# A change to a kernel

A Trainium2 kernel in Tile for eight cores. Each change is traced through the code before it is run; then its result is given, and at the end why.

## The reference

~~~python
import numpy as np
import jax
import jax.numpy as jnp
def _softmax(x, axis=-1):
    return jax.nn.softmax(x, axis=axis)
def _gelu(x):
    return jax.nn.gelu(x, approximate=True)
def _silu(x):
    return jax.nn.silu(x)
def _sigmoid(x):
    return jax.nn.sigmoid(x)
def _layernorm(x, axis=-1, eps=1e-05):
    m = jnp.mean(x, axis=axis, keepdims=True)
    v = jnp.var(x, axis=axis, keepdims=True)
    return (x - m) / jnp.sqrt(v + eps)
def _scatter_add(tgt, idx, src, axis=0):
    return tgt.at[idx].add(src)
def _segment_sum(src, seg, n):
    return jax.ops.segment_sum(src, seg, n)
kernel_name = 'mk_adj_resnorm_d1_adj_r2_d9d0b1'
def setup_float32(seed: int=0):
    np.random.seed(seed)
    _w = jnp.asarray
    def _rec_inputs():
        import jax
        import jax.numpy as jnp
        _gk = jax.random.key(0)
        x = -0.0005207 + 1.001 * jax.random.normal(jax.random.fold_in(_gk, 1), (8192, 128), jnp.float32)
        _a = jax.random.bernoulli(jax.random.fold_in(_gk, 2), 0.000488281, (8192, 8192))
        _a = jnp.logical_or(_a, jnp.swapaxes(_a, -1, -2))
        _a = jnp.logical_or(_a, jnp.eye(8192, dtype=bool))
        _af = _a.astype(jnp.float32)
        adj = _af
        return (x, adj)
    x, adj = _rec_inputs()
    def _L0_gnn_setup():
        import jax, jax.numpy as jnp
        import numpy as np
        NEG_INF = -9000000000000000.0
        NEG_SLOPE = 0.2
        key = jax.random.key(0)
        k1, k2, k3, k4 = jax.random.split(key, 4)
        N, d_in, d_out = (4096, 128, 128)
        x = jax.random.normal(k1, (N, d_in), dtype=jnp.float32)
        adj = jax.random.randint(k2, (N, N), 0, 2).astype(jnp.float32)
        W = jax.random.normal(k3, (d_in, d_out), dtype=jnp.float32) * (1.0 / np.sqrt(d_in))
        a = jax.random.normal(k4, (2 * d_out,), dtype=jnp.float32) * (1.0 / np.sqrt(2 * d_out))
        return {'x': x, 'adj': adj, 'W': W, 'a': a}
    _L0_gnn_all = _L0_gnn_setup()
    _L0_gnn_in = {k: v for k, v in _L0_gnn_all.items() if k in ('W', 'a')}
    del _L0_gnn_all
    return {'x': x, 'adj': adj, 'L0_gnn_W': _L0_gnn_in['W'], 'L0_gnn_a': _L0_gnn_in['a']}
def reference_float32(x, adj, L0_gnn_W, L0_gnn_a):
    import jax
    import jax.numpy as jnp
    def _L0_gnn_ref(x, adj, W, a):
        import jax, jax.numpy as jnp
        import numpy as np
        NEG_INF = -9000000000000000.0
        NEG_SLOPE = 0.2
        d_out = W.shape[1]
        Wh = x @ W
        e_src = Wh @ a[:d_out]
        e_dst = Wh @ a[d_out:]
        e = jax.nn.leaky_relu(e_src[:, None] + e_dst[None, :], NEG_SLOPE)
        N = Wh.shape[0]
        mask = (adj > 0) | jnp.eye(N, dtype=bool)
        e = jnp.where(mask, e, NEG_INF)
        alpha = jax.nn.softmax(e, axis=1)
        h = alpha @ Wh
        return h
    x = _layernorm(x + _L0_gnn_ref(x, adj, L0_gnn_W, L0_gnn_a), axis=-1)
    return x
_drawn_inputs = setup_float32
def setup_float32(seed=0):
    import zlib
    import numpy as np
    out = dict(_drawn_inputs(seed))
    spreads = {}
    factors = {}
    for name, (base, spread) in spreads.items():
        noise = np.random.default_rng([zlib.crc32(name.encode()), seed]).standard_normal(out[name].shape)
        drawn = base * np.exp(spread * noise) if base else spread * noise
        out[name] = jnp.asarray(drawn.astype(out[name].dtype))
    for name, factor in factors.items():
        out[name] = (out[name] * factor).astype(out[name].dtype)
    return out
def setup_inputs():
    return {k: jnp.asarray(v).astype(jnp.bfloat16) for k, v in setup_float32(0).items()}
def reference(**inputs):
    out = reference_float32(**{k: v.astype(jnp.float32) for k, v in inputs.items()})
    return jax.tree.map(lambda v: v.astype(jnp.bfloat16), out)
~~~

## The kernel

This version passes the check below.

~~~python
from concourse import bass, mybir
from concourse.libnrt import PhysicalAddress, get_dma_mask_from_physical, logical_to_physical_core_id
BF = mybir.dt.bfloat16
F32 = mybir.dt.float32
Alu = mybir.AluOpType
Act = mybir.ActivationFunctionType
AX = mybir.AxisListType
ENG = mybir.EngineType
D = 128
R = 1024
RT = R // 128
U = 32
NP = 4
PC = 2
NO = RT // PC
LIM = 40.0
LOGK = -40.0
TCLIP = 100.0
SMIN = -LIM - 0.625
def input_shard_spec():
    return {"adj": (("core_a", "core_b", "hbm"), None), "x": (("core_a", "core_b", "hbm"), None)}
def kernel(tc, ins, outs):
    nc = tc.nc
    x, adj, W, a = ins["x"], ins["adj"], ins["L0_gnn_W"], ins["L0_gnn_a"]
    out = outs[0]
    SYNC = mybir.DependencyInfo(mybir.DependencyClass.Sync, mybir.DependencyReason.DATA)
    LAG = 4
    order, nb = [], 0
    for c in range(16):
        order.append((0, c))
        if c not in (4, 7, 10, 13):
            order.append((1, nb))
            nb += 1
    order += [(1, c) for c in range(nb, 16)]
    batches = [[u, u + 1] for u in range(0, 32, 2)]
    POOL_UNITS = {1, 4, 6, 9, 11, 14, 16, 18, 21, 23, 25}
    NBUF = 13
    with (
        tc.sbuf_pool(name="const", bufs=1) as cp,
        tc.sbuf_pool(name="adjp", bufs=NBUF) as ap_,
        tc.sbuf_pool(name="work", bufs=3) as wp,
        tc.psum_pool(name="psum", bufs=1) as pp,
        tc.manual_schedule(),
    ):
        def const(name, shape, dtype=F32):
            return cp.tile(shape, dtype, name=name)
        x_own = const("x_own", [128, RT, D], BF)
        w_sb = const("w_sb", [128, D], BF)
        a_sb = const("a_sb", [128, 2, D], BF)
        ident = const("ident", [128, 128], BF)
        ident_f = const("ident_f", [128, 128])
        zero = const("zero", [128, 512], BF)
        eps = const("eps", [128, 1])
        ones = const("ones", [128, 1], BF)
        smin = const("smin", [128, 2])
        logk = const("logk", [128, 1])
        prod = const("prod", [128, 2, D])
        wa = const("wa", [128, 2])
        wa4 = const("wa4", [128, 4], BF)
        wlo = const("wlo", [128, 2])
        wsb = const("wsb", [128, 2, 128], BF)
        wmean = const("wmean", [128, 1])
        wc = const("wc", [128, D], BF)
        xT = [const(f"xT{al}", [128, 2, 64, 4], BF) for al in range(2)]
        xTn = [xT[n // 4][:].rearrange("d h q t -> d (h q t)")[:, n % 4 * 128:n % 4 * 128 + 128] for n in range(RT)]
        xTo = [xT[al][:].rearrange("d h q t -> d t (h q)") for al in range(2)]
        xw_own = [const(f"xw_own{k}", [128, 2, D], BF) for k in range(NP)]
        xw = const("xw", [128, NP, 8, 2, D], BF)
        c_own = const("c_own", [128, RT])
        bt = const("bt", [128, 8, 2, RT])
        b_col, tcol = bt[:, :, 0, :], bt[:, :, 1, :]
        bt_own = const("bt_own", [128, 2, RT])
        bo, t_own = bt_own[:, 0, :], bt_own[:, 1, :]
        s_own = const("s_own", [128, RT])
        ts0 = const("ts0", [128, RT, 4])
        rb = const("rb", [128, 2, 2, 256], BF)
        adjd = const("adjd", [128, RT], BF)
        ro = const("ro", [128, RT])
        wo = const("wo", [128, RT])
        nod = const("nod", [128, RT])
        dfix = const("dfix", [128, RT])
        dg = const("dg", [128, RT, 128], BF)
        rec = const("rec", [128, D + 1])
        every = const("every", [128, 8, RT, D], BF)
        y_all = const("y_all", [128, RT, D], BF)
        xc = const("xc", [128, RT, D])
        xs = const("xs", [128, RT])
        xm = const("xm", [128, RT])
        zs = const("zs", [128, RT, 2, 64])
        v = const("v", [128, RT, D])
        s_cl = [zs[:, 0:4].rearrange("p t h q -> p (t h q)"), v[:, 0:4].rearrange("p t d -> p (t d)")]
        vj = const("vj", [128, PC, D], BF)
        ss = const("ss", [128, RT])
        tclip = const("tclip", [128, RT])
        sq = const("sq", [128, 8, RT])
        okp = const("okp", [128, 1])
        okb = const("okb", [128, 1], BF)
        cnt = const("cnt", [1, 1], mybir.dt.int32)
        rstd = const("rstd", [128, RT])
        rs = const("rs", [128, RT])
        nc.sync.dma_start(out=x_own[:].rearrange("p (a t) d -> p a t d", a=2), in_=x[:, :].rearrange("(a p t) d -> p a t d", a=2, t=4))
        nc.scalar.dma_start(out=w_sb[:], in_=W[:, :])
        nc.sync.dma_start(out=a_sb[:], in_=a[:].rearrange("(o k d) -> o k d", o=1, k=2).to_broadcast([128, 2, D]))
        adj_v = adj[:, :].rearrange("(a p t) (r k j) -> p a t k r j", a=2, t=4, r=8, k=NP)
        adj_t = []
        def load_adj(after=None, part=None):
            u = len(adj_t) - (part == 1)
            if part != 1:
                adj_t.append(ap_.tile([128, 4, 2, 256], BF, name="at"))
            at = adj_t[u]
            al, c = order[u]
            k, r = c // 4, c % 4 * 2
            i = slice(0, 2) if part is None else slice(part, part + 1)
            ld = nc.sync.dma_start(out=at[:, :, i], in_=adj_v[:, al, :, k, r:r + 2, :][:, :, i])
            if after is not None:
                tc.add_manual_dep(ld.ins, after.ins.name, SYNC, reason="behind the exchange")
        for _ in range(2):
            load_adj()
        load_adj(part=0)
        pid = nc.sync.partition_id()
        nc.gpsimd.memset(ident[:], 1.0)
        nc.gpsimd.affine_select(out=ident[:], in_=ident[:], pattern=[[-1, 128]], compare_op=Alu.is_equal,
                                fill=0.0, base=0, channel_multiplier=1)
        nc.vector.memset(zero[:], 0.0)
        nc.vector.memset(logk[:], LOGK)
        nc.vector.memset(smin[:, 0:1], -SMIN)
        nc.vector.memset(smin[:, 1:2], LOGK - 0.8 * SMIN)
        nc.vector.memset(eps[:], 1e-5)
        nc.vector.memset(ones[:], 1.0)
        nc.vector.tensor_copy(ident_f[:], ident[:])
        y_every = nc.dram_tensor("y_every", [128, 8, RT * D], BF)
        ccm = tc.collective(replica_groups=[list(range(8))], shared_outs=[bt[:], xw[:], every[:], y_every[:]], sems=2 + NP + NO)
        cc = ccm.__enter__()
        PT = [pp.tile([128, 2, 1024], BF, name=f"pt{i}") for i in range(3)]
        def pt_bf(i):
            return PT[i % 3][:].rearrange("p h (e t q) -> p h e t q", e=4, t=4)
        def pt_f32(i):
            return PT[i % 3][:].bitcast(F32)
        zT = [pp.tile([128, 512], F32, name=f"zT{al}") for al in range(2)]
        sc = zT[1][:, 256:256 + RT * 4].rearrange("p (n k) -> p n k", k=4)
        for _ in range(6):
            nc.tensor.matmul(zT[1][:, :], zero[:, 0:128], zero[:], start=True, stop=True)
        nc.vector.tensor_tensor(prod[:], a_sb[:], w_sb[:].rearrange("p (o d) -> p o d", o=1).to_broadcast([128, 2, D]),
                                Alu.mult)
        nc.vector.tensor_reduce(out=wa[:], in_=prod[:], axis=AX.X, op=Alu.add)
        ptx = [PT[h][:].rearrange("p a (k r) -> p a k r", r=128) for h in range(2)]
        for h in range(2):
            for k in range(4):
                nc.tensor.transpose(ptx[h][:, 0, k, :], x_own[:, h * 4 + k, :], ident[:])
        nc.scalar.activation(vj[:, 0, :], w_sb[:], Act.Copy, accum_out=wmean[:])
        nc.vector.tensor_copy(xTo[0], ptx[0][:, 0, 0:4])
        nc.scalar.copy(xTo[1], ptx[1][:, 0, 0:4])
        nc.gpsimd.tensor_copy(wa4[:, 0:2], wa[:])
        nc.gpsimd.tensor_tensor(wlo[:], wa[:], wa4[:, 0:2], Alu.subtract)
        nc.gpsimd.tensor_copy(wa4[:, 2:4], wlo[:])
        nc.scalar.mul(wmean[:], wmean[:], -1.0 / D)
        nc.scalar.activation(wc[:], w_sb[:], Act.Identity, bias=wmean[:])
        for n in range(RT):
            nc.tensor.matmul(sc[:, n, :], xTn[n], wa4[:], start=True, stop=True)
        for k in range(2):
            nc.vector.tensor_scalar(wsb[:, k, :], zero[:, 0:128], wa4[:, 2 * k:2 * k + 1], None, Alu.add)
        nc.vector.tensor_copy(ts0[:], sc)
        t_inst = nc.vector.tensor_tensor(t_own, ts0[:, :, 1], ts0[:, :, 3], Alu.add)
        nc.vector.tensor_scalar(tclip[:], t_own, TCLIP, -TCLIP, Alu.min, Alu.max)
        nc.scalar.activation(bo, tclip[:], Act.Exp, bias=logk[:], scale=0.8)
        nc.scalar.activation(c_own[:], tclip[:], Act.Exp, scale=0.2)
        pw = pt_f32(0).rearrange("p a (n d) -> p a n d", d=D)
        sbc = [zT[0][:], pt_f32(2)[:, 0, :]]
        def pw_of(n):
            return zT[1][:, n * 128:(n + 1) * 128] if n < 2 else pw[:, n // 4, n % 4, :]
        def mm_xw(n):
            nc.tensor.matmul(pw_of(n), xTn[n], wc[:], start=True, stop=True)
        mm_xw(0)
        mm_xw(1)
        for al in range(2):
            for h in range(2):
                for k in range(2):
                    nc.tensor.matmul(sbc[al][:, h * 256:(h + 1) * 256], wsb[:, k, :],
                                     xT[al][:, h].rearrange("d q t -> d t q"),
                                     start=k == 0, stop=k == 1)
        for n in range(2, RT):
            mm_xw(n)
        def evac_xw(k, engine):
            c = c_own[:, 2 * k:2 * k + 2]
            if k == 1:
                pass
            elif engine is nc.vector:
                nc.vector.tensor_copy(xw_own[k][:, :, D - 1], c)
            else:
                nc.scalar.copy(xw_own[k][:, :, D - 1], c)
            for e in range(2):
                n = 2 * k + e
                src, dst = pw_of(n)[:, 0:D - 1], xw_own[k][:, e, 0:D - 1]
                if engine is nc.vector:
                    last = nc.vector.tensor_scalar(dst, src, c[:, e:e + 1], None, Alu.mult)
                else:
                    last = nc.scalar.activation(dst, src, Act.Copy, scale=c[:, e:e + 1])
            return last
        nc.scalar.activation(s_cl[0], sbc[0], Act.Relu, bias=smin[:, 0:1])
        e_inst = evac_xw(0, nc.vector)
        nc.vector.tensor_scalar(s_cl[1], sbc[1], SMIN, None, Alu.max)
        inc = cc.remote_dma_broadcast_einops(
            bt[:].rearrange("p r i n -> p r (i n)"), bt_own[:].rearrange("p i n -> p (i n)"), remote_sem=cc.sems[0],
            repeat="R p f -> S p R f")
        def send_xw(k):
            inc = cc.remote_dma_broadcast_einops(
                xw[:, k].rearrange("p r e d -> p r (e d)"), xw_own[k][:].rearrange("p n d -> p (n d)"),
                remote_sem=cc.sems[1 + k], repeat="R p f -> S p R f")
            cc.wait_inc(cc.sems[1 + k], inc, acquire=[xw[:, k]])
        send_xw(0)
        cc.wait_inc(cc.sems[0], inc, acquire=[bt[:]])
        for al in range(2):
            rba = rb[:, al].rearrange("p h f -> p (h f)")
            nc.scalar.activation(rba, s_cl[al], Act.Exp, bias=(smin[:, 1:2], logk[:])[al], scale=-0.8)
        for k in range(1, NP):
            evac_xw(k, nc.scalar)
        nc.gpsimd.tensor_copy(rec[:, 0:D - 1], ident_f[:, 0:D - 1])
        nc.gpsimd.tensor_scalar(rec[:, D - 1:D], ident_f[:, D - 1:D], 1.0, None, Alu.subtract)
        nc.gpsimd.tensor_copy(rec[:, D:D + 1], ident_f[:, D - 1:D])
        def scores():
            nc.vector.tensor_tensor(s_own[:], ts0[:, :, 0], ts0[:, :, 2], Alu.add)
            nc.vector.tensor_scalar(wo[:], s_own[:], SMIN, None, Alu.max)
        def diagonal():
            nc.vector.tensor_scalar(nod[:], adjd[:], 0.0, None, Alu.is_le)
            nc.vector.tensor_tensor(wo[:], bo, ro[:], Alu.max)
            nc.vector.tensor_tensor(dfix[:], wo[:], nod[:], Alu.mult)
        def in_range():
            nc.vector.tensor_tensor(sq[:], tcol, tcol, Alu.mult)
            nc.vector.tensor_scalar(sq[:], sq[:], LIM * LIM, None, Alu.is_le)
            nc.vector.tensor_reduce(out=okp[:], in_=sq[:], axis=AX.XY, op=Alu.min)
            nc.vector.tensor_copy(okb[:], okp[:])
        def diag_matrix(n):
            nc.scalar.activation(dg[:, n, :], ident[:], Act.Copy, scale=dfix[:, n:n + 1])
        def row_sum(t):
            nc.scalar.activation(xc[:, t, :], x_own[:, t, :], Act.Copy, accum_out=xs[:, t:t + 1])
        def center(t):
            nc.scalar.activation(xc[:, t, :], x_own[:, t, :], Act.Identity, bias=xm[:, t:t + 1])
        vjobs = {2: scores, 6: diagonal, 12: in_range}
        sjobs = {3: [lambda: [row_sum(t) for t in range(3)]],
                 4: [lambda: nc.scalar.activation(ro[:], wo[:], Act.Exp, bias=logk[:], scale=-0.8), lambda: [row_sum(t) for t in range(3, 5)]],
                 5: [lambda: [row_sum(t) for t in range(5, 8)]],
                 6: [lambda: nc.scalar.mul(xm[:], xs[:], -1.0 / D), lambda: [center(t) for t in range(2)]],
                 7: [lambda: [diag_matrix(n) for n in range(4)]], 8: [lambda: [diag_matrix(n) for n in range(4, 8)]],
                 9: [lambda: [center(t) for t in range(2, 5)]], 10: [lambda: [center(t) for t in range(5, 8)]]}
        pts, pTs, gts = {}, {}, {}
        def tile_of(c, e):
            return c // 4, c % 4 * 2 + e // 2, e % 2
        def stage_tr(u):
            at = adj_t[u]
            pt = pt_bf(u + 1)
            for e in range(4):
                for t in range(4):
                    for h in range(2):
                        q = slice(h * 64, (h + 1) * 64)
                        nc.tensor.transpose(pt[:, h, e, t, :], at[q, t, e // 2, e % 2 * 128:e % 2 * 128 + 128], ident[q, q])
            pts[u] = pt
        def stage_g(u):
            al, c = order[u]
            if al:
                return
            gt = wp.tile([128, 2, 2, 4, 256], BF, name="gt", bufs=7)
            gts[c] = gt
            for e in range(4):
                k, r, e2 = tile_of(c, e)
                n = 2 * k + e2
                nc.vector.tensor_scalar(gt[:, :, :, e, :].rearrange("p a h f -> p (a h) f"),
                                        rb[:].rearrange("p a h f -> p (a h) f"), b_col[:, r, n:n + 1], None, Alu.max)
        def stage_ew(u):
            al, c = order[u]
            pT = wp.tile([128, 2, 4, 256], BF, name="pT", bufs=7)
            g = gts[c][:, al].rearrange("p h e r -> p (h e r)")
            f = lambda ap: ap.rearrange("p h e r -> p (h e r)")
            pin = pts[u].rearrange("p h e t q -> p (h e t q)")
            if u in POOL_UNITS:
                av = wp.tile([128, 2048], BF, name="av", bufs=2)
                nc.scalar.activation(av[:], pin, Act.Sign)
                last = nc.gpsimd.tensor_tensor(f(pT[:]), av[:], g, Alu.mult)
            else:
                last = nc.vector.tensor_tensor(f(pT[:]), pin, g, Alu.min)
            pTs[u] = pT
            return last
        done = [0, 0]
        def stage_mm(u, part=None):
            al, c = order[u]
            for e in range(4):
                k, r, e2 = tile_of(c, e)
                w = 256 if part is None else 128
                p = pTs[u][:, :, e, w * (part or 0):w * (part or 0) + w].rearrange("p h (t q) -> p t h q", q=64)
                nc.tensor.matmul(zT[al][:, 2 * w * (part or 0):2 * w * (part or 0) + 2 * w], xw[:, k, r, e2, :], p,
                                 start=(not done[al] and e == 0), stop=(part is not None or done[al] == (15, 13)[al] and e == 3), skip_group_check=part is not None)
            if part == 0:
                return
            done[al] += 1
            if done[al] == 12:
                for n in range(4 * al, 4 * al + 4):
                    h, q0 = n % 4 // 2, n % 2 * 32
                    z = zT[al][:].rearrange("d (t h q) -> d t h q", h=2, q=64)
                    nc.tensor.matmul(
                        z[:, :, h, q0:q0 + 32], xw_own[n // 2][:, n % 2, :], dg[:, n, :].rearrange("k (q t) -> k t q", t=4),
                        start=False, stop=False, skip_group_check=True)
        out_v = out[:, :].rearrange("(r a p t) d -> p a r t d", r=8, a=2, t=4)
        def evac_z(t0, n):
            al, f = t0 // 4, t0 % 4 * 128
            for i, copy in enumerate((nc.scalar.copy, nc.vector.tensor_copy)):
                t = t0 + i * n // 2
                c = f + i * n * 64
                copy(zs[:, t:t + n // 2].rearrange("p t h q -> p (t h q)"), zT[al][:, c:c + n * 64])
        def project(t0, n, slot):
            ph = pt_f32(slot).rearrange("p a (b d) -> p (a b) d", d=1024 // n)
            for k in range(n):
                nc.tensor.matmul(ph[:, k, 0:D + 1], zs[:, t0 + k, :, :].rearrange("p h q -> p (h q)"), rec[:], start=True, stop=True)
            return ph
        def residual(t0, n, ph):
            nc.vector.reciprocal(rs[:, t0:t0 + n], ph[:, :, D])
            for k in range(n):
                t = t0 + k
                nc.vector.scalar_tensor_tensor(v[:, t, :], ph[:, k, 0:D], rs[:, t:t + 1], xc[:, t, :], Alu.mult, Alu.add)
                nc.scalar.activation(vj[:, k % PC, :], v[:, t, :], Act.Square, accum_out=ss[:, t:t + 1])
            ts_ = slice(t0, t0 + n)
            nc.scalar.activation(rstd[:, ts_], ss[:, ts_], Act.Sqrt, bias=eps[:], scale=1.0 / D)
        def finish(t0, n, engine):
            ts_ = slice(t0, t0 + n)
            nc.vector.reciprocal(rstd[:, ts_], rstd[:, ts_])
            for t in range(t0, t0 + n):
                engine.tensor_scalar(y_all[:, t, :], v[:, t, :], rstd[:, t:t + 1], None, Alu.mult)
        def to_rank0(cs):
            for arm in tc.SwitchCoreId([ENG.Pool, ENG.SP]):
                rank = arm.logical % 8
                first = arm.logical - rank
                node = arm.node_id_4
                dst = logical_to_physical_core_id(first, node)
                for c in cs:
                    ts_ = slice(c * PC, (c + 1) * PC)
                    al, t0 = c * PC // 4, c * PC % 4
                    sem = cc.sems[1 + NP + c]
                    if rank:
                        pa = PhysicalAddress.from_phys(dst, node_id=node)
                        cc.remote_dma(every[:, rank, ts_, :], y_all[:, ts_, :], remote_sem=sem, pid=pa.pnc, routing_id=pa.rid,
                                      dma_engine_mask=get_dma_mask_from_physical(int(arm) % 128, dst))
                    else:
                        inc = sum(bin(get_dma_mask_from_physical(logical_to_physical_core_id(first + r, node), dst)).count("1")
                                  for r in range(1, 8))
                        cc.wait_inc(sem, inc, acquire=[every[:, 1:8, ts_, :]])
                        nc.sync.dma_start(out=out_v[:, al, 0, t0:t0 + PC, :], in_=y_all[:, ts_, :])
                        nc.sync.dma_start(out=out_v[:, al, 1:8, t0:t0 + PC, :], in_=every[:, 1:8, ts_, :])
        load_adj(after=t_inst, part=1)
        done_units = []
        sched = {}
        for b, us in enumerate(batches):
            for u in us:
                sched.setdefault(b + (1 if u not in POOL_UNITS else 3), []).append(u)
        stage_g(0)
        stage_g(1)
        for b in range(len(batches) + 1):
            us = batches[b] if b < len(batches) else []
            for u in us:
                stage_tr(u)
                if b == 0:
                    for _ in range((3, 9)[u]):
                        nc.tensor.matmul(zT[1][:], zero[:, 0:128], zero[:], start=True, stop=True)
            ew = sorted(us, key=lambda u: u not in POOL_UNITS)
            for u in ew:
                if u not in POOL_UNITS:
                    stage_ew(u)
            for u in ew:
                if u in POOL_UNITS:
                    stage_ew(u)
            if b in vjobs:
                vjobs[b]()
            for u in batches[b + 1] if b + 1 < len(batches) else []:
                stage_g(u)
            if b in (0, 4, 7):
                if b == 0:
                    nc.vector.tensor_copy(xw_own[1][:, :, D - 1], c_own[:, 2:4])
                send_xw({0: 1, 4: 2, 7: 3}[b])
            while len(adj_t) < min(U, [8, 9, 12, 14, 16][b] if b < 5 else U, len(done_units) + 2 + NBUF):
                load_adj()
            if b == 2:
                nc.sync.dma_start(
                    out=adjd[:], in_=adj[:, :].flatten()[bass.ds(pid * R, R, 8 * R + 1)].rearrange("(n p) -> p n", n=RT))
            done_units.extend(us)
            if b == 13:
                nc.scalar.activation(rs[:, 0:1], eps[:], Act.Sqrt)
            for job in sjobs.get(b, []):
                job()
            if us and us[-1] == U - 1:
                ph = project(0, 4, 0)
                cn = pt_f32(0)[0:1, 0, 200:201]
                nc.tensor.matmul(cn, okb[:], ones[:], start=True, stop=True)
                nc.vector.tensor_copy(cnt[:], cn)
                residual(0, 4, ph)
            for u in sched.get(b, []):
                if u < U - 2:
                    stage_mm(u)
                if done[0] == 16 and u == 26:
                    evac_z(0, 4)
        last = [U - 2, U - 1]
        for u in last:
            stage_mm(u, 0)
        evac_z(4, 2)
        for u in last:
            stage_mm(u, 1)
        ph2 = project(4, 2, 1)
        finish(0, 4, nc.gpsimd)
        to_rank0([0, 1])
        residual(4, 2, ph2)
        evac_z(6, 2)
        ph3 = project(6, 2, 2)
        finish(4, 2, nc.vector)
        to_rank0([2])
        residual(6, 2, ph3)
        finish(6, 2, nc.vector)
        to_rank0([3])
        safe = nc.values_load(cnt[0:1, 0:1], min_val=0, max_val=128)
        with tc.If(safe < 128):
            def flat(dtype):
                at = ap_.tile([128, 4, 2, 256], BF, name="at")
                return at[:].rearrange("p t r c -> p (t r c)").bitcast(dtype)[:, 0:1024]
            small = const("small", [128, 16])
            mx = const("mx", [128, 8])
            t_row = nc.dram_tensor("t_row", [8 * R], F32)
            for r in range(8):
                nc.gpsimd.dma_start(out=t_row[r * R:(r + 1) * R].rearrange("(n p) -> p n", p=128), in_=tcol[:, r, :])
            def chunk(n, ch):
                at, tr, pen = flat(BF), flat(F32), flat(F32)
                nc.gpsimd.dma_start(out=at, in_=adj[n * 128:(n + 1) * 128, ch * R:(ch + 1) * R])
                nc.gpsimd.dma_start(out=tr, in_=t_row[ch * R:(ch + 1) * R].rearrange("(o c) -> o c", o=1).to_broadcast([128, R]))
                nc.vector.tensor_scalar(pen, at, 0.0, -1e30, Alu.is_le, Alu.mult)
                return tr, pen
            def lrelu(dst, src):
                nc.vector.scalar_tensor_tensor(dst, src, 0.2, src, Alu.mult, Alu.max)
            for n in range(RT):
                s, t = s_own[:, n:n + 1], t_own[:, n:n + 1]
                neg_m, wd, u0, u1 = (small[:, i:i + 1] for i in range(4))
                for ch in range(8):
                    tr, pen = chunk(n, ch)
                    nc.vector.tensor_tensor(pen, pen, tr, Alu.add)
                    nc.vector.tensor_reduce(out=mx[:, ch:ch + 1], in_=pen, axis=AX.X, op=Alu.max)
                nc.vector.tensor_reduce(out=u0, in_=mx[:], axis=AX.X, op=Alu.max)
                nc.vector.tensor_tensor(u0, u0, t, Alu.max)
                nc.vector.tensor_tensor(u0, u0, s, Alu.add)
                lrelu(u1, u0)
                nc.vector.tensor_scalar(neg_m, u1, -1.0, None, Alu.mult)
                zf = zT[0]
                for ch in range(8):
                    tr, pen = chunk(n, ch)
                    z, l, p = flat(F32), flat(F32), flat(BF)
                    nc.vector.tensor_scalar(z, tr, s, None, Alu.add)
                    lrelu(l, z)
                    nc.vector.tensor_scalar(z, tr, TCLIP, -TCLIP, Alu.min, Alu.max)
                    nc.vector.scalar_tensor_tensor(l, z, -0.2, l, Alu.mult, Alu.add)
                    nc.vector.tensor_tensor(l, l, pen, Alu.add)
                    nc.scalar.activation(p, l, Act.Exp, bias=neg_m)
                    pt = PT[ch % 3][:].rearrange("p a (i r) -> p a i r", r=128)
                    for i in range(RT):
                        nc.tensor.transpose(pt[:, 0, i, :], p[:, i * 128:(i + 1) * 128], ident[:])
                    pTf = flat(BF)
                    nc.vector.tensor_copy(pTf, pt[:, 0].rearrange("p i r -> p (i r)"))
                    for i in range(RT):
                        nc.tensor.matmul(zf[:, 0:D], pTf[:, i * 128:(i + 1) * 128], xw[:, i // 2, ch, i % 2, :],
                                         start=ch == 0 and i == 0, stop=False)
                nc.vector.tensor_tensor(u0, s, t, Alu.add)
                lrelu(u1, u0)
                nc.vector.scalar_tensor_tensor(u1, tclip[:, n:n + 1], -0.2, u1, Alu.mult, Alu.add)
                nc.scalar.activation(wd, u1, Act.Exp, bias=neg_m)
                nc.vector.tensor_tensor(wd, wd, nod[:, n:n + 1], Alu.mult)
                nc.vector.tensor_scalar(dg[:, n, :], ident[:], wd, None, Alu.mult)
                nc.tensor.matmul(zf[:, 0:D], dg[:, n, :], xw_own[n // 2][:, n % 2, :], start=False, stop=True)
                h, xr = flat(F32)[:, 0:D], flat(BF)[:, 0:D]
                nc.gpsimd.dma_start(out=xr, in_=x[n * 128:(n + 1) * 128, :])
                nc.vector.reciprocal(u0, zf[:, D - 1:D])
                nc.vector.tensor_scalar(h[:, 0:D - 1], zf[:, 0:D - 1], u0, None, Alu.mult)
                nc.vector.tensor_reduce(out=u1, in_=h[:, 0:D - 1], axis=AX.X, op=Alu.add)
                nc.vector.tensor_scalar(h[:, D - 1:D], u1, -1.0, None, Alu.mult)
                nc.vector.tensor_tensor(h, h, xr, Alu.add)
                nc.vector.tensor_reduce(out=u0, in_=h, axis=AX.X, op=Alu.add)
                nc.vector.tensor_scalar(u0, u0, -1.0 / D, None, Alu.mult)
                nc.vector.tensor_scalar(h, h, u0, None, Alu.add)
                sqh = flat(F32)[:, 0:D]
                nc.vector.tensor_tensor(sqh, h, h, Alu.mult)
                nc.vector.tensor_reduce(out=u0, in_=sqh, axis=AX.X, op=Alu.add)
                nc.scalar.activation(u1, u0, Act.Sqrt, bias=eps[:], scale=1.0 / D)
                nc.vector.reciprocal(u0, u1)
                nc.vector.tensor_scalar(y_all[:, n, :], h, u0, None, Alu.mult)
            inc = cc.remote_dma_broadcast_einops(
                y_every[:], y_all[:].rearrange("p n d -> p (n d)"), remote_sem=cc.sems[1 + NP + NO], repeat="R p f -> S p R f")
            cc.wait_inc(cc.sems[1 + NP + NO], inc, acquire=[y_every[:]])
            nc.gpsimd.dma_start(out=out[:, :].rearrange("(r n p) d -> p r n d", r=8, p=128),
                              in_=y_every[:].rearrange("p r (n d) -> p r n d", n=RT))
        ccm.__exit__(None, None, None)
~~~

## The check

Each version is built for the chip and then run in the instruction-level simulator with its race detector on. The run must end, and the outputs must be finite and agree with the reference within bounds. A version can fail by a data race, a semaphore race, a deadlock, NaN or inf, wrong values, a read of memory that it has not written, or a refusal by the build. The simulator fills memory that was never written with NaN and refuses most reads of bytes that still belong to an earlier tile. Tile gives a tile its slot at its first write; tiles of one tag take their slots in the order in which the code first writes them, while other ready work may be reordered; a deadlock over slots is found when the kernel is built. The race detector takes semaphore waits and drains, with what follows from them, as order. Queue order serves between TensorE's matmuls and transposes, except in the row-tile case below; on another engine it does not order a compute instruction's write after an earlier compute instruction's read, whatever the distance. It also counts as data races, when nothing orders them, two engines on one PSUM bank and 32-partition quadrant, reads included; two matmuls from different row tiles of one tiling mode into one bank and quadrant; and two Pool instructions in which different Q7 cores both read or both write the same 16 partitions, the cores being counted from each operand's start partition. A wait on an engine's compute instruction covers its earlier compute instructions. Most reads of SBUF or PSUM bytes last written under another tensor's name are refused, padding included.

## Change 1, to the kernel above

~~~diff
--- before.py
+++ after.py
@@ -32,8 +32,8 @@
             order.append((1, nb))
             nb += 1
     order += [(1, c) for c in range(nb, 16)]
-    batches = [[u, u + 1] for u in range(0, 32, 2)]
-    POOL_UNITS = {1, 4, 6, 9, 11, 14, 16, 18, 21, 23, 25}
+    batches = [[0, 1], [2, 3], [4, 5]] + [[u, u + 1, u + 2] for u in range(6, 30, 3)] + [[30, 31]]
+    POOL_UNITS = {1, 4, 6, 9, 12, 15, 18, 21, 24}
     NBUF = 13
     with (
         tc.sbuf_pool(name="const", bufs=1) as cp,
@@ -235,13 +235,12 @@
             nc.scalar.activation(xc[:, t, :], x_own[:, t, :], Act.Copy, accum_out=xs[:, t:t + 1])
         def center(t):
             nc.scalar.activation(xc[:, t, :], x_own[:, t, :], Act.Identity, bias=xm[:, t:t + 1])
-        vjobs = {2: scores, 6: diagonal, 12: in_range}
-        sjobs = {3: [lambda: [row_sum(t) for t in range(3)]],
-                 4: [lambda: nc.scalar.activation(ro[:], wo[:], Act.Exp, bias=logk[:], scale=-0.8), lambda: [row_sum(t) for t in range(3, 5)]],
-                 5: [lambda: [row_sum(t) for t in range(5, 8)]],
-                 6: [lambda: nc.scalar.mul(xm[:], xs[:], -1.0 / D), lambda: [center(t) for t in range(2)]],
-                 7: [lambda: [diag_matrix(n) for n in range(4)]], 8: [lambda: [diag_matrix(n) for n in range(4, 8)]],
-                 9: [lambda: [center(t) for t in range(2, 5)]], 10: [lambda: [center(t) for t in range(5, 8)]]}
+        vjobs = {2: scores, 5: diagonal, 9: in_range}
+        sjobs = {3: [lambda: [row_sum(t) for t in range(4)]],
+                 4: [lambda: nc.scalar.activation(ro[:], wo[:], Act.Exp, bias=logk[:], scale=-0.8), lambda: [row_sum(t) for t in range(4, 8)]],
+                 5: [lambda: nc.scalar.mul(xm[:], xs[:], -1.0 / D), lambda: [center(t) for t in range(3)]],
+                 6: [lambda: [diag_matrix(n) for n in range(4)]], 7: [lambda: [diag_matrix(n) for n in range(4, 8)]],
+                 8: [lambda: [center(t) for t in range(3, 8)]]}
         pts, pTs, gts = {}, {}, {}
         def tile_of(c, e):
             return c // 4, c % 4 * 2 + e // 2, e % 2
@@ -345,10 +344,11 @@
                         nc.sync.dma_start(out=out_v[:, al, 1:8, t0:t0 + PC, :], in_=every[:, 1:8, ts_, :])
         load_adj(after=t_inst, part=1)
         done_units = []
+        U1 = max(u for u in range(U) if order[u][0] == 0)
         sched = {}
         for b, us in enumerate(batches):
             for u in us:
-                sched.setdefault(b + (1 if u not in POOL_UNITS else 3), []).append(u)
+                sched.setdefault(b + (1 if u not in POOL_UNITS else 2), []).append(u)
         stage_g(0)
         stage_g(1)
         for b in range(len(batches) + 1):
@@ -369,17 +369,17 @@
                 vjobs[b]()
             for u in batches[b + 1] if b + 1 < len(batches) else []:
                 stage_g(u)
-            if b in (0, 4, 7):
+            if b in (0, 3, 5):
                 if b == 0:
                     nc.vector.tensor_copy(xw_own[1][:, :, D - 1], c_own[:, 2:4])
-                send_xw({0: 1, 4: 2, 7: 3}[b])
-            while len(adj_t) < min(U, [8, 9, 12, 14, 16][b] if b < 5 else U, len(done_units) + 2 + NBUF):
+                send_xw({0: 1, 3: 2, 5: 3}[b])
+            while len(adj_t) < min(U, [8, 9, 12, 15, 18][b] if b < 5 else U, len(done_units) + len(us) + NBUF):
                 load_adj()
             if b == 2:
                 nc.sync.dma_start(
                     out=adjd[:], in_=adj[:, :].flatten()[bass.ds(pid * R, R, 8 * R + 1)].rearrange("(n p) -> p n", n=RT))
             done_units.extend(us)
-            if b == 13:
+            if b == 9:
                 nc.scalar.activation(rs[:, 0:1], eps[:], Act.Sqrt)
             for job in sjobs.get(b, []):
                 job()
@@ -392,7 +392,7 @@
             for u in sched.get(b, []):
                 if u < U - 2:
                     stage_mm(u)
-                if done[0] == 16 and u == 26:
+                if done[0] == 16 and u == U1:
                     evac_z(0, 4)
         last = [U - 2, U - 1]
         for u in last:
~~~

### Trace

1. Hunks in diff order.
 - `batches`: three pairs, eight triples over units 6 to 29, and a last pair. `POOL_UNITS` shrinks to nine. These touch tags `at`, `pT`, `gt`, `av` and banks `PT[0..2]`.
 - `vjobs`/`sjobs`: the same jobs at earlier batches, touching `wo`, `ro`, `dfix`, `xs`, `xm`, `xc`, `dg`.
 - New `U1`; the Pool lag in `sched` goes from 3 to 2.
 - `send_xw` 2 and 3 move to batches 3 and 5; the `load_adj` limits change.
 - The dummy Sqrt on `rs[:, 0:1]` moves to b == 9.
 - The evacuation test becomes `u == U1`; it touches `zT[0]` and `zs[:, 0:4]`.

2. The unit order by hand. `order` skips a second-half entry after c = 4, 7, 10, 13. It gives u0 (0,0), u1 (1,0), up to u7 (1,3), then u8 (0,4), u9 (0,5), u10 (1,4), u11 (0,6), u12 (1,5), u13 (0,7), u14 (0,8), u15 (1,6), u16 (0,9), u17 (1,7), u18 (0,10), u19 (0,11), u20 (1,8), u21 (0,12), u22 (1,9), u23 (0,13), u24 (0,14), u25 (1,10), u26 (0,15), u27 (1,11), then u28 to u31 are (1,12) to (1,15). So `U1` is 26, the constant it replaces. Batches: b0 [0,1], b1 [2,3], b2 [4,5], b3 [6,7,8], b4 [9,10,11], ..., b9 [24,25,26], b10 [27,28,29], b11 [30,31]; the loop runs b = 0 to 12.

3. The matmul schedule with `sched.setdefault(b + (1 if u not in POOL_UNITS else 2), [])`: b1 [0], b2 [1,2,3], b3 [5], b4 [4,7,8], b5 [6,10,11], b6 [9,13,14], b7 [12,16,17], b8 [15,19,20], b9 [18,22,23], b10 [21,25,26], b11 [24,27,28,29], b12 [30,31]. The last pair is skipped by `u < U - 2` and done in halves later.

4. `pT` has 7 slots. First writes run 0,1,2,3,5,4,7,8,6,10,11,9,13,14,12,... Does an allocation need a matmul that PE reaches only later? Slot reuse: u8 (b3) needs u0 (matmul b1); u6 needs u1 (b2); u9 (b4) needs u5 (b3); u13 (b5) needs u4 (b4); u16 (b6) needs u6 (b5); u27 (b10) needs u18 (b9); u30 (b11) needs u21 (b10); u31 needs u25 (b10). Each release is in an earlier batch, so PE's in-order stream does not close a cycle. The peak is 7 live, in b4 for instance 4,6,7,8,10,11,9.

5. `gt` has 7 slots, freed by the second-half unit's elementwise step. c = 7 and 8 are written at b4, needing u1 (b0) and u3 (b1); c = 9 at b5 needs u5 (b2); c = 10 and 11 at b6 need u7 (b3) and u10 (b4); c = 12 and 13 at b7 need u12 (b5) and u15 (b6); c = 14 and 15 at b8 need u17 (b6) and u20 (b7). All come earlier. `av` has 2 slots at one Pool unit per batch or fewer; that closes.

6. PT rotation: `pt_bf(u + 1)` uses bank pair (u+1)%3, so a triple takes all three, and transposes of u wait for the elementwise read of u-3. For u9 that is u6 in b3: ACT's `Sign`, issued before b4. No transpose waits on its own batch. At b11, u30 and u31 use PT[1] and PT[2]; `project(0, 4, 0)` uses PT[0], last read for u29 in b10. No conflict.

7. Adjacency loads: the limit `len(done_units) + len(us) + NBUF` allows unit u once transposes of u-13 have been emitted, because `stage_tr` of `us` precedes the loop. b5 gives min(32, 12+3+13) = 28, b6 gives 31, b7 gives 32. b3 needs units up to 8 (12 loaded), b4 up to 11 (12 loaded), b5 up to 14 (18 loaded). `[...][b] if b < 5` stays inside the list.

8. Moved jobs. `scores` (b2) writes `wo`; `ro` is made at b4; `diagonal` at b5 reads `ro` and `adjd`, loaded at b2. Row sums 0 to 7 finish at b4, `xm` at b5, centers at b5 and b8, before `residual` at b11. `diag_matrix` at b6 and b7 precedes its reads: `done[0]` reaches 12 at u18 in b9, `done[1]` at u27 in b11. `okb` (b9) precedes its matmul at b11. All writes precede reads in program order, and Tile adds the waits.

9. Exchange: chunk 2 is sent at b3 and first read by u14 in b6; chunk 3 is sent at b5 and first read by u21 in b10. `xw_own[2]` and `[3]` are written by ACT before the loop. Each keeps its own semaphore `cc.sems[1 + k]` and its wait. This closes.

10. Evacuation: does `if done[0] == 16 and u == U1: evac_z(0, 4)` still fire? First-half units are 0,2,4,6,8,9,11,13,14,16,18,19,21,23,24,26, sixteen in all. Matmuls by batch: b1 0; b2 2; b4 4,8; b5 6,11; b6 9,13,14; b7 16; b8 19; b9 18,23; b10 21,26; b11 24. Running `done[0]`: 1, 2, 4, 6, 9, 10, 11, 13, then 14 after u21 and 15 after u26. At u == 26 the count is 15, so the test is false. u24 = (0,14) is now in `POOL_UNITS` in batch 9, hence scheduled at b11. There `done[0]` becomes 16, but u is 24, so the test is false again. In the version before, u24 was not a Pool unit and ran at 13, and u23 (Pool) ran at 14 ahead of u26. `evac_z(0, 4)` is therefore never called; the later calls are only `evac_z(4, 2)` and `evac_z(6, 2)`.

11. What does `project(0, 4, 0)` then read at b11? It reads `zs[:, t0 + k]` for t 0 to 3. Are those bytes unwritten? `s_cl[0]` is `zs[:, 0:4]` itself, a view of the same tile, and `nc.scalar.activation(s_cl[0], sbc[0], Act.Relu, bias=smin[:, 0:1])` filled all 512 columns on 128 partitions. The bytes belong to the same tile name, so neither a NaN fill nor the earlier-tile refusal applies, and the ACT write to PE read is a tracked dependency.

12. The values: each partition holds relu(score + 40.625), about 40 and equal over partitions. `rec` column D picks partition 127, so `ph[:, :, D]` is about 40 and its reciprocal is finite. Columns 0 to 126 divided by it give about 1, and column 127 gives -127 from its -1 entries. `v` is then x centred plus 1, with about -127 in the last column. The Sqrt and reciprocal stay finite, and `y_all[:, 0:4]` has a last feature near -11 and the rest shrunk to small numbers. Half of every core's rows, t 0 to 3, are wrong by far more than any rounding.

13. The guard does not rescue it: `safe` counts partitions whose `tcol` is in range, independent of `zs`. With these inputs all 128 pass and the fallback is not taken.

14. Weighing: slots, banks, loads, jobs and exchange close. The missed evacuation is certain on every schedule, since it is decided while the Python loop emits code, and it raises no memory error because the region was filled by the score clamp. Forecast: the run ends with finite but wrong rows in the first half of each core's block.

Verdict before the run: it gives wrong values (chance of passing: 2 in 100).

### Result

The version gave wrong values.

~~~text
AssertionError: relative error 9.610998e-01 > 2e-2
assert 0.9610997878200402 < 0.02
~~~

## Trying a fix

Step 10 found the fault behind relative error 9.610998e-01: u24 in `POOL_UNITS` lands in b11, so `evac_z(0, 4)` is never called. A repair must put all sixteen first-half matmuls before `project(0, 4, 0)`; relaxing `u == U1` alone would evacuate after that read.

~~~diff
--- before.py
+++ after.py
@@ -34,5 +34,5 @@
     order += [(1, c) for c in range(nb, 16)]
     batches = [[0, 1], [2, 3], [4, 5]] + [[u, u + 1, u + 2] for u in range(6, 30, 3)] + [[30, 31]]
-    POOL_UNITS = {1, 4, 6, 9, 12, 15, 18, 21, 24}
+    POOL_UNITS = {1, 4, 6, 9, 12, 15, 18, 21, 25}
     NBUF = 13
     with (
~~~

Now b10 holds [21, 24, 26] and b11 [25, 27, 28, 29]. `done[0]` reaches 16 at u26, so `evac_z(0, 4)` precedes the projection. `done[1]` still reaches 12 at u27, and u29 still carries the stop. `pT` peaks at 7 live tiles, `av` keeps one Pool unit per batch, and no `gt` is allocated after u25. The remaining risk is a fault in the triples or moved sends that the wrong values hid. Chance of passing: 88 in 100.

The patched version passed the check.

The run confirms the cure inside the simulator; the patched version was not run on a chip. It moves unit 24's matmul a batch earlier, and unit 25's a batch later. It keeps the triples, nine Pool units and the lag of 2, and gives up only unit 24's place on Pool, which unit 25 takes. `u == U1` still relies on unit 26 being the last first-half matmul, so testing the counter's step to 16 would be sturdier, though the copy must still precede `project(0, 4, 0)`.

## Why change 1 failed

The rule comes from the code: a Python test decides what is emitted. The copy needs two things to be true on one trip: the counter at 16 and the unit equal to `U1`. Before the change, the units ran in an order that ended the first half with 26, since unit 24 ran at 13 and unit 23 at 14 ahead of 26. A chip would receive the same program without the copies, so it would be harmed as well (not run).

The trace in hindsight. Step 10 decided it, and steps 11 and 12 explain why the result is finite.

Two steps are false in detail. Step 7 says "b4 up to 11 (12 loaded)"; the loop at b3 has already raised the loads to min(32, 15, 22) = 15. Step 9 says chunk 3 is "first read by u21 in b10"; unit 23 is (0,13), also chunk 3, and its matmul runs in b9. Neither touches the fault.

Step 13's "all 128 pass" was not computed from the inputs. The result supports it: the fallback would have rewritten every `y_all` row. The patched version leaves the batches, the Pool lag of 2 and the moved sends in place, and its pass supports the trace's findings on slots, loads and exchange in the simulator; no run tested those hunks alone.

To carry over. When units are regrouped or their lags changed, recount by hand any Python condition that pairs a completion counter with one particular unit, and check that both halves become true on the same trip. Where the skipped copy's destination doubles as earlier scratch of the same tile, and that scratch filled all of it with finite values, no memory check will report it.
